# A change to a kernel

A Trainium2 kernel in raw Bass. Each change is traced through the code before it is run; then its result is given, and at the end why.

## The inputs

From the reference program:

~~~python
kernel_name = 'mk_adj_preln_d4_adj_r2_d8c0f4'
~~~

The reference program's inputs, by name, type and shape:

~~~text
x: float32 [4096, 256]
adj: int32 [4096, 4096]
L0_gnn_W: float32 [256, 256]
L0_gnn_a: float32 [512, 1]
L1_gnn_W_self: float32 [256, 256]
L1_gnn_b_self: float32 [256]
L1_gnn_W_nb: float32 [256, 256]
L1_gnn_b_nb: float32 [256]
L1_gnn_W_comb: float32 [512, 256]
L1_gnn_b_comb: float32 [256]
L2_gnn_W_w: float32 [256, 256]
L2_gnn_W_b: float32 [256]
L2_gnn_a: float32 [64, 1]
L3_gnn_W: float32 [256, 256]
L3_gnn_a1: float32 [256]
L3_gnn_a2: float32 [256]
~~~

## The kernel

This version passes the check below. Parts that the changes do not touch are left out, as marked.

~~~python
from contextlib import ExitStack
import numpy as np
import concourse.bass as bass
from concourse import mybir
ALU = mybir.AluOpType
ACT = mybir.ActivationFunctionType
AX = mybir.AxisListType
F32, BF16 = mybir.dt.float32, mybir.dt.bfloat16
I32, I16, U32 = mybir.dt.int32, mybir.dt.int16, mybir.dt.uint32
ds = bass.ds
P = 128
N = 4096
D = 256
T = N // P
JB = N // P
KC = D // P
# ... lines 17 to 23 stand in the diff
    def __init__(self, index, heads, bias):
        self.index, self.heads, self.bias = index, heads, bias
        self.att = heads > 0
        self.own = 0 if heads else D
        self.sums = heads * (D // heads + 1) if heads else D + 1
# ... lines 29 to 35 stand in the diff
        self.nc, self.name, self.all = nc, name, []
        self.apart = self.one("apart")
        self.vln = self.one("vln")
# ... lines 39 to 41 left out
        self.hT = self.one("hT")
        self.o_ps = self.one("o_ps")
        self.o = self.one("o")
# ... lines 45 to 50 stand in the diff
        return self.all[-1]
    def two(self, what):
        return [self.one(f"{what}{p}") for p in range(2)]
# ... lines 54 to 68 left out
        self.base = self.one("base")
# ... lines 70 to 83 left out
class LayerSems(Sems):
    def __init__(self, nc, name):
# ... lines 86 to 89 left out
        self.cs = self.one("cs")
        self.mx = self.one("mx")
        self.abps = self.one("abps")
        self.ab_cp = self.one("ab_cp")
        self.y = self.one("y")
        self.ye = self.one("ye")
        self.own_in = self.two("own_in")
        self.maskf_in = self.one("maskf_in")
        self.masks_in = self.one("masks_in")
        self.acc_done = self.two("acc_done")
        self.acc_free = self.two("acc_free")
        self.idx = self.two("idx")
        self.row_cp = self.two("row_cp")
# ... lines 103 to 108 stand in the diff
        self.e = self.two("e")
        self.pv = self.two("pv")
        self.row_in = self.two("row_in")
        self.by_pool = self.row_in
def build(nc, A, out):
    with ExitStack() as ctx:
        def sb(name, shape, dt=F32):
            return ctx.enter_context(nc.sbuf_tensor(name, shape, dt))
        table = [nc.dram_tensor(f"table{l.index}", [N, l.row], F32, kind="Internal").ap() for l in LAYERS]
        own_d = [A["x"]] + [nc.dram_tensor(f"own{l.index}", [N, D + l.own], F32, kind="Internal").ap()
                            for l in LAYERS[1:]]
        block_d = nc.dram_tensor("block_masks", [(T + 1) * MAXB * P, W], BF16, kind="Internal").ap()
        identf = sb("identf", [P, P])
        identb = sb("identb", [P, 4, P], BF16)
# ... lines 123 to 125 left out
        zrow = sb("zrow", [1, 512], BF16)
        wp = [sb(f"wp{l.index}", [P, KC, l.cols]) for l in LAYERS]
        brow = [sb(f"brow{l.index}", [1, l.cols]) if l.bias else None for l in LAYERS]
        raw = [sb(f"raw{i}", [P, KC, D]) for i in range(4)]
        rawT = [sb(f"rawT{i}", [P, KC, D]) for i in range(2)]
        comb = sb("comb", [P, 2 * KC, D])
        bcol = sb("bcol", [P, 2, KC])
# ... lines 133 to 139 stand in the diff
        nblk = sb("nblk", [1, 4], I32)
        arena = sb("arena", [P, 2, MAXB * 2 * ROW])
        flat = arena[:, :, :].rearrange("p a b -> p (a b)")
        at = [0]
        def carve(words, dt, pattern=None, **k):
            v = flat[:, at[0]:at[0] + words].bitcast(dt)
            at[0] += words
            return v.rearrange(pattern, **k) if pattern else v
        MT = P + 2
        maskN = [carve(N // 2, BF16) for _ in range(2)]
        maskT = [carve(JB * MT // 2, BF16, "p (b m) -> p b m", b=JB) for _ in range(2)]
        onehot = [carve(N // 2, BF16, "p (k b) -> p k b", b=JB) for _ in range(2)]
        slots = carve(N // 2, I16, "p (k b) -> p k b", b=JB)
        assert at[0] <= 2 * MAXB * 2 * ROW
        flag = sb("flag", [P, JB], BF16)
        cum = sb("cum", [P, JB])
        rank = sb("rank", [P, JB])
        rank16 = sb("rank16", [P, 2, JB], I16)
# ... lines 158 to 164 stand in the diff
        rowsc = [sb(f"rowsc{k}", [P, T * 8]) for k in range(2)]
        rows = [sb(f"rows_{c}", [P, ROW]) for c in range(2)]
        idx = [sb(f"idx_{c}", [P, 1], I32) for c in range(2)]
# ... lines 168 to 174 stand in the diff
        prob = [sb(f"prob_{c}", [P, 8, P]) for c in range(2)]
# ... lines 176 to 181 stand in the diff
        mhalf = sb("mhalf", [P, 1])
        rstd = sb("rstd", [P, 1])
        hc = sb("hc", [P, D])
# ... lines 185 to 188 left out
        bank = [ctx.enter_context(nc.psum_tensor(f"bank{i}", [P, 512], F32)) for i in range(8)]
        z = [bank[0:2], bank[2:4]]
        acc = bank[4:6]
        tpb, opb = bank[6], bank[7]
# ... lines 193 to 216 stand in the diff
            eng.sem_inc(S.apart, 1)
        def blocks_of(eng, t):
# ... lines 219 to 231 stand in the diff
                pool.wait_ge(S.vln, t * 3 + 3 + 1)
                nc.gpsimd.tensor_tensor(rstd[:, :], veps[:, :], mhalf[:, :], ALU.pow).then_inc(S.rstd, 1)
            return step
        def add_up(pool, S, l):
            def step(t, p, i):
                pool.wait_ge(S.o, t + 2)
                pool.wait_ge(S.hs, t + 2)
                nc.gpsimd.tensor_tensor(hsum[:, 0:l.sums], hsum[:, 0:l.sums], tab[p][:, 0:l.sums], ALU.add)\
                  .then_inc(S.hs, 1)
            return step
        def turn(pe, S):
            def step(t, p, i):
                pe.wait_ge(S.hc, t + 2)
                pe.wait_ge(S.hT, t + 1)
                for k in range(KC):
                    last = nc.tensor.transpose(tpb[:, k * P:(k + 1) * P], hc[:, k * P:(k + 1) * P], identf[:, :])
                last.then_inc(S.hT_ps, 1)
            return step
        def turn_out(act, S):
            def step(t, p, i):
                act.wait_ge(S.hT_ps, t + 2)
                act.wait_ge(S.o_ps, t + 1)
                nc.scalar.activation(hT[:, :, :].rearrange("p k i -> p (k i)"), tpb[:, 0:D], ACT.Relu)\
                  .then_inc(S.hT, 1)
            return step
        def project(pe, S, l):
            def step(t, p, i):
                pe.wait_ge(S.hT, t + 2)
                pe.wait_ge(S.o, t + 1)
                o = opb[:, 0:l.cols]
                for k in range(KC):
                    last = nc.tensor.matmul(o, hT[:, k, :], wp[l.index][:, k, :], start=(k == 0),
                                            stop=(k == KC - 1 and not l.bias))
                if l.bias:
                    last = nc.tensor.matmul(o, onesf[0:1, :], brow[l.index][:, :], start=False, stop=True)
                last.then_inc(S.o_ps, 1)
            return step
        def project_out(act, S, l):
            def step(t, p, i):
                H = l.heads
                act.wait_ge(S.o_ps, t + 2)
                act.wait_ge(S.st_tab[p], i * 16 + 1)
                if l.att:
                    F = D // H
                    dst = tab[p][:, 0:l.sums].rearrange("p (h f) -> p h f", h=H)[:, :, 0:F]
                    nc.scalar.copy(dst, opb[:, 0:D].rearrange("p (h f) -> p h f", h=H))
# ... lines 278 to 286 stand in the diff
                nc.vector.bn_stats(stats[:, :], xo[p][:, 0:D]).then_inc(S.vln, 1)
                dve.wait_ge(S.vln, t * 3 + 2)
                apart(dve, S)
                nc.vector.bn_aggr(mv[:, :], stats[:, :]).then_inc(S.vln, 1)
                dve.wait_ge(S.vln, t * 3 + 2 + 1)
                nc.vector.tensor_scalar(veps[:, :], mv[:, 1:2], EPS, None, ALU.add).then_inc(S.vln, 1)
            return step
        def center(dve, S):
            def step(t, p, i):
                dve.wait_ge(S.rstd, t + 2)
                dve.wait_ge(S.hT_ps, t + 1)
                nc.vector.tensor_scalar(hc[:, :], xo[p][:, 0:D], mv[:, 0:1], rstd[:, 0:1], ALU.subtract, ALU.mult)\
                  .then_inc(S.hc, 1)
            return step
        def listing(blk, S):
            @blk.sync
            def _(sp):
                def w_in(dst, src):
                    sp.dma_start(dst, src).then_inc(S.w_in, 16)
# ... lines 306 to 320 left out
                def x_tile(t, p, i):
                    sp.wait_ge(S.x_used[p], i + 1)
                    sp.dma_start(xo[p][:, 0:D], rows_of(A["x"], t)).then_inc(S.x_in[p], 16)
                def masks_out(t, p, i):
                    sp.wait_ge(S.base, t + 2)
                    first, count = blocks_of(sp, t)
                    with sp.Fori(0, count) as b:
                        g = first + b
                        for c in range(2):
                            sp.wait_ge(S.blk[c], g + 2)
# ... lines 331 to 337 stand in the diff
                for p in range(2):
                    sp.wait_ge(S.st_tab[p], 16 * T // 2 + 1)
            @blk.gpsimd
            def _(pool):
                nc.gpsimd.memset(identf[:, :], 0.0).then_inc(S.const, 1)
                nc.gpsimd.memset(upper[:, :], 1.0).then_inc(S.const, 1)
                nc.gpsimd.iota(slots, [[1, P], [0, JB]], base=0, channel_multiplier=0).then_inc(S.ident, 1)
                nc.gpsimd.iota(place32[:, :, 0], [[1, JB]], base=0, channel_multiplier=0).then_inc(S.ident, 1)
                nc.gpsimd.iota(place32[:, :, 1], [[0, JB]], base=0, channel_multiplier=1).then_inc(S.ident, 1)
                pool.wait_ge(S.const, 2 + 1)
                nc.gpsimd.affine_select(out=identf[:, :], in_=identf[:, :], compare_op=ALU.not_equal, fill=1.0,
                                        base=0, pattern=[[-1, P]], channel_multiplier=1).then_inc(S.ident, 1)
                nc.gpsimd.affine_select(out=upper[:, :], in_=upper[:, :], compare_op=ALU.is_ge, fill=0.0,
                                        base=0, pattern=[[1, P]], channel_multiplier=-1).then_inc(S.ident, 1)
                nc.gpsimd.memset(hsum[:, :], 0.0).then_inc(S.hs, 1)
                def adjacency(t, p, i):
                    pool.wait_ge(S.cnt[p], i + 1)
                    pool.dma_start(maskN[p], rows_of(A["adj"], t)).then_inc(S.mask_in[p], 16)
                tiles(pool, (adjacency, 2), (root(pool, S), -1), (add_up(pool, S, LAYERS[0]), -2))
                pool.wait_ge(S.base, T + 1)
            @blk.tensor
            def _(pe):
# ... lines 360 to 398 left out
                def ranks_of(t, p, i):
                    pe.wait_ge(S.flag, t + 2)
                    pe.wait_ge(S.base, t + 1)
# ... lines 402 to 404 left out
                def pick(t, p, i):
                    pe.wait_ge(S.base, t + 2)
                    first, count = blocks_of(pe, t)
# ... lines 408 to 422 left out
            def _(act):
                act.wait_ge(S.wset, 1 + 1)
                def keep_masks(t, p, i):
                    for q in range(4):
                        act.wait_ge(S.mt, t * 4 + q + 2)
                        nc.scalar.copy(maskT[p][:, 8 * q:8 * q + 8, 0:P], tb16[q % 2]).then_inc(S.mtc, 1)
                def block_masks(t, p, i):
                    act.wait_ge(S.base, t + 2)
                    first, count = blocks_of(act, t)
# ... lines 432 to 441 left out
            def _(dve):
                V = [0]
                def link(ins):
                    V[0] += 1
                    ins.then_inc(S.v, 1)
# ... lines 447 to 456 left out
                nc.vector.memset(none[0][:, :], 0.0).then_inc(S.ini, 1)
# ... lines 458 to 461 left out
                for i, dst in enumerate((rawT[0][:, :, :], rawT[1][:, :, :], wp[2][:, :, 0:D], wp[3][:, :, 0:D])):
                    dve.wait_ge(S.wt, i + 2)
                    ins = nc.vector.tensor_copy(dst, bank[i][:, :].rearrange("p (k n) -> p k n", k=KC))
                    if i < 2:
                        ins.then_inc(S.wtc, 1)
# ... lines 467 to 475 left out
                for l in (LAYERS[0], LAYERS[2], LAYERS[3]):
                    H, F = l.heads, D // l.heads
# ... lines 478 to 491 left out
                def ranking(t, p, i):
                    dve.wait_ge(S.pre, t + 2)
                    k = [0]
                    def step(ins):
                        k[0] += 1
                        ins.then_inc(S.rankv, 1)
                        dve.wait_ge(S.rankv, t * R + k[0] + 1)
# ... lines 499 to 510 left out
                    for c in range(2):
                        ins = nc.vector.tensor_scalar(rank16[:, c, :], rank[:, :], -2.0 * N - c * P, None, ALU.add)
                    ins.then_inc(S.base, 1)
                def columns(t, p, i):
                    dve.wait_ge(S.base, t + 2)
                    apart(dve, S)
                    first, count = blocks_of(dve, t)
                    with dve.Fori(0, count) as b:
# ... lines 519 to 529 left out
                        for c in range(2):
# ... lines 531 to 535 left out
                            nc.vector.tensor_tensor(index[:, ds(g * 2 + c, 1)], rank[:, c:c + 1],
                                                    picked[c][:, P + 1:P + 2], ALU.add).then_inc(S.indexed[c], 1)
# ... lines 538 to 540 left out
                def x_center(t, p, i):
                    center(dve, S)(t, p, i)
                    dve.wait_ge(S.hc, t + 2)
                    dve.sem_inc(S.x_used[p], 1)
                tiles(dve, (flags, 1), (x_stats, -1), (columns, 0), (ranking, 1), (x_center, -1))
# ... lines 546 to 570 stand in the diff
                    sp.dma_start(own[p][:, 0:D + l.own], rows_of(own_d[l.index], t)).then_inc(S.own_in[p], 16)
# ... lines 572 to 585 stand in the diff
                if nxt and nxt.att:
                    if l.att:
                        pool.wait_ge(S.cs_ps, 1 + 1)
                    nc.gpsimd.memset(hsum[:, :], 0.0).then_inc(S.hs, 1)
                def gather(c):
                    nc.gpsimd.indirect_dma_start(
                        rows[c][:, 0:l.row], None, table[l.index][:, :],
                        bass.IndirectOffsetOnAxis(idx[c][:, :].bitcast(U32), 0)).then_inc(S.row_in[c], 16)
                for c in range(2):
                    nc.gpsimd.tensor_copy(idx[c][:, :], index[:, c:c + 1]).then_inc(S.idx[c], 1)
# ... lines 596 to 603 stand in the diff
                            pool.wait_ge(S.row_cp[c], g + 2)
                            nc.gpsimd.tensor_copy(idx[c][:, :], index[:, ds(g * 2 + 2 + c, 1)]).then_inc(S.idx[c], 1)
                        for c in range(2):
                            pool.wait_ge(S.idx[c], g + 3)
                            if l.att:
# ... lines 609 to 618 stand in the diff
                        g = first + b
                        for c in range(2):
                            pool.wait_ge(S.t[c], g + 2)
                            sc = score[c][:, 0:l.heads, :]
# ... lines 623 to 634 stand in the diff
                    pool.wait_ge(S.row_in[c], total * 16 + 16)
                    apart(pool, S)
            @blk.tensor
            def _(pe):
                H = l.heads
# ... lines 640 to 648 stand in the diff
                    hb = min(H, 4)
                    with pe.Fori(0, count) as b:
                        g = first + b
                        for c in range(2):
                            pe.wait_ge(S.row_in[c], g * 16 + 16)
                            pe.wait_ge(S.zx[c], g + 1)
                            m = maskf[:, ds(b, 1), c * P:(c + 1) * P].rearrange("q a w -> q (a w)")
                            for h in range(0, H, 4):
                                o = z[c][h // 4]
                                nc.tensor.matmul(o[:, 0:hb * P], m,
                                                 identb[:, 0:hb, :].rearrange("p a b -> p (a b)"),
                                                 start=True, stop=False)
                                for k in range(hb):
                                    s = l.sums + h + k
                                    last_mm = nc.tensor.matmul(
# ... lines 664 to 675 stand in the diff
                            pe.wait_ge(S.e[c], g + 2)
                            pe.wait_ge(S.row_cp[c], g + 2)
                            for h in range(max(H, 1)):
                                r = arena[:, p, ds(b * (2 * ROW) + (c * ROW + h * F), F)]
                                wt = prob[c][:, h, :] if l.att else mask32[c][:, :]
# ... lines 681 to 687 stand in the diff
                                         stop=True).then_inc(S.acc_done[p], 1)
                def row_terms(t, p, i):
                    pe.wait_ge(S.ab[p], i + 2)
                    for v in range(2):
                        for h in range(H):
                            mm = nc.tensor.matmul(z[v][h // 4][:, (h % 4) * P:(h % 4 + 1) * P],
                                                  ab[p][:, v, h:h + 1].to_broadcast([P, P]), identf[:, :],
# ... lines 695 to 728 stand in the diff
                            nc.scalar.activation(prob[c][:, 0:H, :], score[c][:, 0:H, :], ACT.Exp)\
                              .then_inc(S.e[c], 1)
                def elu(t, p, i):
                    act.wait_ge(S.y, t + 2)
                    nc.scalar.activation(yneg[:, :], yneg[:, :], ACT.Exp).then_inc(S.ye, 1)
                def row_terms(t, p, i):
                    act.wait_ge(S.abps, t + 2)
                    for v in range(2):
                        for h in range(0, H, 4):
                            n = min(4, H)
# ... lines 739 to 753 stand in the diff
                H = l.heads
                for p in range(2):
                    ins = nc.vector.memset(tab[p][:, :], 1.0)
# ... lines 757 to 766 stand in the diff
                        ins.then_inc(S.mx, 1)
                        dve.wait_ge(S.mx, t * MX + k[0] + 1)
                    step(nc.vector.memset(scmax[p][:, 0:H, :], -BIG))
                    apart(dve, S)
                    with dve.Fori(0, count) as b:
                        g = first + b
                        for c in range(2):
                            dve.wait_ge(S.z[c], g + 2)
                            for h in range(0, H, 4):
                                n = min(4, H)
                                ins = nc.vector.tensor_reduce(
                                    scmax[p][:, h:h + n, ds(b * 2 + c, 1)],
                                    z[c][h // 4][:, 0:n * P].rearrange("p (h i) -> p h i", h=n), AX.X, ALU.max)
                            ins.then_inc(S.zx[c], 1)
                    for c in range(2):
                        dve.wait_ge(S.zx[c], first + count + 1)
                    zm, s, m = small[:, 0, 0:H], small[:, 1, 0:H], small[:, 2, 0:H]
                    step(nc.vector.tensor_reduce(zm, scmax[p][:, 0:H, :], AX.X, ALU.max))
                    dve.wait_ge(S.abps, t + 1)
# ... lines 786 to 800 stand in the diff
                        with dve.Fori(0, count) as b:
                            g = first + b
                            for c in range(2):
                                dve.wait_ge(S.row_cp[c], g + 2)
# ... lines 805 to 814 stand in the diff
                                                                         low[c][:, h, :], ALU.add, ALU.max)
                                ins.then_inc(S.t[c], 1)
                    else:
                        dve.wait_ge(S.masks_in, (first + count) * 16 + 1)
                        apart(dve, S)
                        with dve.Fori(0, count) as b:
                            g = first + b
                            for c in range(2):
                                dve.wait_ge(S.pv[c], g + 1)
                                m = masks[:, ds(b, 1), c * P:(c + 1) * P].rearrange("q a w -> q (a w)")
                                nc.vector.tensor_scalar(mask32[c][:, :], m, -1.0, None, ALU.is_gt).then_inc(S.e[c], 1)
                YD = (2, 2, 2, 1)[l.index]
                def link(ins, t, k):
                    ins.then_inc(S.yd, 1)
                    dve.wait_ge(S.yd, t * YD + k + 1)
                def divide(t, p, i):
                    dve.wait_ge(S.acc_done[p], i + 2)
                    if l.att:
                        F = D // H
# ... lines 834 to 836 left out
                        ins = nc.vector.tensor_tensor(yh, a[:, :, 0:F], den[:, 0:H].unsqueeze(2).to_broadcast([P, H, F]),
                                                      ALU.mult)
                        ins.then_inc(S.acc_free[p], 1)
# ... lines 840 to 842 left out
                    else:
                        link(nc.vector.tensor_scalar(den[:, 0:1], acc[p][:, D:D + 1], 1.0, None, ALU.max), t, 1)
                        link(nc.vector.reciprocal(den[:, 1:2], den[:, 0:1]), t, 2)
                        dve.wait_ge(S.own_in[p], 16 * (i + 1) + 1)
                        nc.vector.scalar_tensor_tensor(y[:, :], acc[p][:, 0:D], den[:, 1:2], own[p][:, D:2 * D],
                                                       ALU.mult, ALU.add).then_inc(S.acc_free[p], 1)
                def result(t, p, i):
                    x = own[p][:, 0:D]
                    xn = xo[p][:, 0:D]
                    dve.wait_ge(S.own_in[p], 16 * (i + 1) + 1)
                    dve.wait_ge(S.st_own[p], i * 16 + 1)
                    dve.wait_ge(S.acc_free[p], i + 2)
                    if l.index == 3:
                        nc.vector.tensor_tensor(xn, y[:, :], x, ALU.add).then_inc(S.xo[p], 1)
                    elif l.index == 1:
                        nc.vector.scalar_tensor_tensor(xn, y[:, :], 0.0, x, ALU.max, ALU.add)\
                          .then_inc(S.xo[p], 1)
                    else:
                        dve.wait_ge(S.ye, t + 2)
                        link(nc.vector.scalar_tensor_tensor(y[:, :], y[:, :], 0.0, yneg[:, :], ALU.max, ALU.add), t, 2)
                        nc.vector.scalar_tensor_tensor(xn, y[:, :], -1.0, x, ALU.add, ALU.add)\
                          .then_inc(S.xo[p], 1)
# ... lines 865 to 877 stand in the diff
                if s not in S.by_pool:
                    nc.gpsimd.sem_inc(s, 1)
# ... lines 880 to 885 left out
        for l in LAYERS:
            nxt = LAYERS[l.index + 1] if l.index < 3 else None
            phase(f"layer{l.index}_", lambda blk, S, l=l, nxt=nxt: layer(blk, l, nxt, S), LayerSems)
# ... lines 889 to 905 left out
~~~

## The check

Each version is built for the chip and then run in the instruction-level simulator with its race detector on. The run must end, and the outputs must be finite and agree with the reference within bounds. A version can fail by a data race, a semaphore race, a deadlock, NaN or inf, wrong values, a read of memory that it has not written, or a refusal by the build. The simulator fills memory that was never written with NaN and refuses most reads of bytes that still belong to an earlier tile. The race detector takes semaphore waits and drains, with what follows from them, as order. Queue order serves between TensorE's matmuls and transposes, except in the row-tile case below; on another engine it does not order a compute instruction's write after an earlier compute instruction's read, whatever the distance. It also counts as data races, when nothing orders them, two engines on one PSUM bank and 32-partition quadrant, reads included; two matmuls from different row tiles of one tiling mode into one bank and quadrant; and two Pool instructions in which different Q7 cores both read or both write the same 16 partitions, the cores being counted from each operand's start partition. A wait on an engine's compute instruction covers its earlier compute instructions. Most reads of SBUF or PSUM bytes last written under another tensor's name are refused, padding included.

## Change 1, to the kernel above

~~~diff
--- before.py
+++ after.py
@@ -17,7 +17,6 @@
 W = 2 * P
 MAXB = N // W
 BIG = 1e30
-FLOOR = -1e20
 SLOPE = 0.2
 EPS = 1e-5
 class Layer:
@@ -29,7 +28,8 @@
         self.row = self.sums + heads
         self.cols = 2 * D if not heads else D + 2 * heads
 LAYERS = [Layer(0, 1, False), Layer(1, 0, True), Layer(2, 8, True), Layer(3, 1, False)]
-ROW = max(l.row for l in LAYERS)
+BLOCKS = "blocks"
+ROW = max(l.row + l.heads for l in LAYERS)
 OWN = D + max(l.own for l in LAYERS)
 class Sems:
     def __init__(self, nc, name):
@@ -45,6 +45,7 @@
         self.hs = self.one("hs")
         self.st_tab = self.two("st_tab")
         self.st_own = self.two("st_own")
+        self.st_self = self.two("st_self")
         self.xo = self.two("xo")
     def one(self, what):
         self.all.append(self.nc.alloc_semaphore(name=self.name + what))
@@ -103,6 +104,7 @@
         self.z = self.two("z")
         self.zx = self.two("zx")
         self.ab = self.two("ab")
+        self.none = self.two("none")
         self.low = self.two("low")
         self.t = self.two("t")
         self.nm = self.two("nm")
@@ -133,7 +135,7 @@
         bcomb = sb("bcomb", [1, D])
         avec = [sb("avec0", [P, 2, D]), None, sb("avec2", [P, 2, 32]), sb("avec3", [P, 2, D])]
         prod = sb("prod", [P, D])
-        index = sb("index", [P, 2 * (T + 1) * MAXB], I32)
+        index = sb("index", [P, 2 * (T + 1) * MAXB + 4], I32)
         base = sb("base", [1, T + 2], I32)
         blocks = sb("blocks", [1, T], I32)
         nblkf = sb("nblkf", [1, 1])
@@ -158,7 +160,8 @@
         place32 = sb("place32", [P, JB, 2], I32)
         block = [sb(f"block{c}", [P, P], BF16) for c in range(2)]
         own = [sb(f"own_{p}", [P, OWN]) for p in range(2)]
-        xo = [sb(f"xo_{p}", [P, OWN]) for p in range(2)]
+        xo = [sb(f"xo_{p}", [P, D]) for p in range(2)]
+        selfp = [sb(f"selfp_{p}", [P, D]) for p in range(2)]
         tab = [sb(f"tab_{p}", [P, ROW]) for p in range(2)]
         maskf = sb("maskf", [P, MAXB, W], BF16)
         masks = sb("masks", [P, MAXB, W], BF16)
@@ -168,7 +171,7 @@
         scmax = [sb(f"scmax_{p}", [P, 8, 2 * MAXB]) for p in range(2)]
         small = sb("small", [P, 6, 8])
         ab = [sb(f"ab_{p}", [P, 2, 8]) for p in range(2)]
-        none = [sb(f"none_{p}", [P, P]) for p in range(2)]
+        none = [sb(f"none_{p}", [P, P], BF16) for p in range(2)]
         abB = [sb(f"abB_{p}", [P, 2, 8, P]) for p in range(2)]
         low = [sb(f"low_{c}", [P, 8, P]) for c in range(2)]
         score = [sb(f"score_{c}", [P, 8, P]) for c in range(2)]
@@ -176,6 +179,7 @@
         mask32 = [sb(f"mask32_{c}", [P, P]) for c in range(2)]
         hsum = sb("hsum", [P, ROW])
         csum = sb("csum", [P, ROW])
+        csb = sb("csb", [P, 3, ROW], BF16)
         stats = sb("stats", [P, 6])
         mv = sb("mv", [P, 2])
         veps = sb("veps", [P, 1])
@@ -193,24 +197,37 @@
         tb16 = [bank[i][:, :].bitcast(BF16).rearrange("p (b i) -> p b i", b=8) for i in range(2)]
         counts, ranks, picked = bank[4], bank[5], bank[2:4]
         def tiles(eng, *steps):
-            leads = [lead for _, lead in steps]
-            def run(t):
-                for step, lead in steps:
-                    if 0 <= t + lead < T:
-                        step(t + lead, (t + lead) % 2, (t + lead) // 2)
+            leads = [step[1] for step in steps]
+            marked = [step[1] for step in steps if BLOCKS in step]
+            def run(tile):
+                bases = {}
+                for lead in range(min(marked), max(marked) + 2) if marked else ():
+                    if tile(lead) or tile(lead - 1):
+                        at_ = tile(lead)[0] if tile(lead) else T
+                        bases[lead] = load(eng, base, at_, 0, T * MAXB)
+                for step in steps:
+                    where = tile(step[1])
+                    if where and BLOCKS in step:
+                        first = bases[step[1]]
+                        count = nc.s_assert_within(
+                            eng.snap(bases[step[1] + 1] - first), 1, MAXB,
+                            skip_runtime_bounds_check_because="4096 columns fill at most MAXB blocks")
+                        step[0](*where, first, count, bases[step[1] + 1])
+                    elif where:
+                        step[0](*where)
+            def fixed(t):
+                return lambda lead: (t + lead, (t + lead) % 2, (t + lead) // 2) if 0 <= t + lead < T else None
             lo = -min(leads + [0])
             lo += lo % 2
             hi = T - max(leads + [0])
             hi -= hi % 2
             for t in range(-max(leads), lo):
-                run(t)
+                run(fixed(t))
             with eng.Fori(0, (hi - lo) // 2) as j:
                 for q in range(2):
-                    for step, lead in steps:
-                        c = lo + q + lead
-                        step(j * 2 + c, c % 2, j + c // 2)
+                    run(lambda lead: (j * 2 + (lo + q + lead), (lo + q + lead) % 2, j + (lo + q + lead) // 2))
             for t in range(hi, T - min(leads)):
-                run(t)
+                run(fixed(t))
         def load(eng, tensor, at_, lo, hi):
             return eng.value_load(tensor[0:1, ds(at_, 1)], min_val=lo, max_val=hi)
         def apart(eng, S):
@@ -219,13 +236,15 @@
             return load(eng, base, t, 0, T * MAXB - 1), load(eng, blocks, t, 1, MAXB)
         def rows_of(ap, t):
             return ap[ds(t * P, P), :]
-        def stores(sp, S, l):
+        def ap_cols(ap, t, lo, hi):
+            return ap[ds(t * P, P), lo:hi]
+        def table_out(sp, S, l):
             def step(t, p, i):
                 sp.wait_ge(S.o, t + 2)
                 apart(sp, S)
                 sp.dma_start(rows_of(table[l.index], t), tab[p][:, 0:l.row]).then_inc(S.st_tab[p], 16)
-                if l.index:
-                    sp.dma_start(rows_of(own_d[l.index], t), xo[p][:, 0:D + l.own]).then_inc(S.st_own[p], 16)
+                if not l.att:
+                    sp.dma_start(ap_cols(own_d[l.index], t, D, 2 * D), selfp[p][:, :]).then_inc(S.st_self[p], 16)
             return step
         def root(pool, S):
             def step(t, p, i):
@@ -278,9 +297,9 @@
                     nc.scalar.copy(tab[p][:, l.sums:l.row], opb[:, D:D + H])
                     nc.scalar.copy(rowsc[l.index % 2][:, ds(t * H, H)], opb[:, D + H:D + 2 * H]).then_inc(S.o, 1)
                 else:
-                    act.wait_ge(S.st_own[p], i * 16 + 1)
+                    act.wait_ge(S.st_self[p], i * 16 + 1)
                     nc.scalar.copy(tab[p][:, 0:D], opb[:, 0:D])
-                    nc.scalar.copy(xo[p][:, D:2 * D], opb[:, D:2 * D]).then_inc(S.o, 1)
+                    nc.scalar.copy(selfp[p][:, :], opb[:, D:2 * D]).then_inc(S.o, 1)
             return step
         def stats_of(dve, S):
             def step(t, p, i):
@@ -331,7 +350,7 @@
                         for c in range(2):
                             sp.dma_start(block_d[ds(g * P, P), c * P:(c + 1) * P], block[c][:, :])\
                               .then_inc(S.blk_out, 16)
-                tiles(sp, (x_tile, 0), (stores(sp, S, LAYERS[0]), -2), (masks_out, 0))
+                tiles(sp, (x_tile, 0), (table_out(sp, S, LAYERS[0]), -2), (masks_out, 0))
                 total = load(sp, base, T, 1, T * MAXB)
                 sp.wait_ge(S.blk_out, total * 32 + 1)
                 apart(sp, S)
@@ -546,25 +565,21 @@
         def layer(blk, l, nxt, S):
             @blk.sync
             def _(sp):
-                def masks_in(t, into, sem):
-                    first, count = blocks_of(sp, t)
+                def masks_in(first, count, into, sem):
                     with sp.Fori(0, count) as b:
                         g = first + b
                         sp.dma_start(into[:, ds(b, 1), :].rearrange("q a w -> q (a w)"),
                                      block_d[ds(g * P, P), :]).then_inc(sem, 16)
-                def for_maxima(t, p, i):
-                    if l.att:
-                        before = load(sp, base, t, 0, T * MAXB)
-                        for c in range(2):
-                            sp.wait_ge(S.z[c], before + 1)
-                            apart(sp, S)
-                        masks_in(t, maskf, S.maskf_in)
-                def for_scores(t, p, i):
-                    before = load(sp, base, t, 0, T * MAXB)
+                def for_maxima(t, p, i, first, count, end):
                     for c in range(2):
-                        sp.wait_ge(S.nm[c] if l.att else S.e[c], before + 1)
+                        sp.wait_ge(S.z[c], first + 1)
                         apart(sp, S)
-                    masks_in(t, masks, S.masks_in)
+                    masks_in(first, count, maskf, S.maskf_in)
+                def for_scores(t, p, i, first, count, end):
+                    for c in range(2):
+                        sp.wait_ge(S.nm[c] if l.att else S.e[c], first + 1)
+                        apart(sp, S)
+                    masks_in(first, count, masks, S.masks_in)
                 def own_in(t, p, i):
                     sp.wait_ge(S.xo[p], i + 1)
                     apart(sp, S)
@@ -572,14 +587,17 @@
                 def result_out(t, p, i):
                     sp.wait_ge(S.xo[p], i + 2)
                     apart(sp, S)
-                    sp.dma_start(rows_of(out, t), xo[p][:, 0:D]).then_inc(S.st_own[p], 16)
-                if nxt:
-                    tiles(sp, (for_maxima, 2), (stores(sp, S, nxt), -2), (own_in, 1), (for_scores, 1))
-                else:
-                    tiles(sp, (for_maxima, 2), (own_in, 1), (result_out, -1), (for_scores, 1))
+                    sp.dma_start(ap_cols(own_d[nxt.index], t, 0, D) if nxt else rows_of(out, t), xo[p][:, :])\
+                      .then_inc(S.st_own[p], 16)
+                steps = [(table_out(sp, S, nxt), -3)] if nxt else []
+                if l.att:
+                    steps.append((for_maxima, 2, BLOCKS))
+                tiles(sp, *steps, (for_scores, 1, BLOCKS), (result_out, -1), (own_in, 1))
                 for p in range(2):
                     if nxt:
                         sp.wait_ge(S.st_tab[p], 16 * T // 2 + 1)
+                    if nxt and not nxt.att:
+                        sp.wait_ge(S.st_self[p], 16 * T // 2 + 1)
                     sp.wait_ge(S.st_own[p], 16 * T // 2 + 1)
             @blk.gpsimd
             def _(pool):
@@ -596,8 +614,7 @@
                 for c in range(2):
                     pool.wait_ge(S.idx[c], 1 + 1)
                     gather(c)
-                def next_rows(t, p, i):
-                    first, count = blocks_of(pool, t)
+                def next_rows(t, p, i, first, count, end):
                     with pool.Fori(0, count) as b:
                         g = first + b
                         for c in range(2):
@@ -609,11 +626,8 @@
                                 pool.wait_ge(S.z[c], g + 2)
                             apart(pool, S)
                             gather(c)
-                def mask_add(t, p, i):
-                    if not l.att:
-                        return
-                    first, count = blocks_of(pool, t)
-                    pool.wait_ge(S.masks_in, (first + count) * 16 + 1)
+                def mask_add(t, p, i, first, count, end):
+                    pool.wait_ge(S.masks_in, end * 16 + 1)
                     apart(pool, S)
                     with pool.Fori(0, count) as b:
                         g = first + b
@@ -623,12 +637,12 @@
                             m = masks[:, ds(b, 1), c * P:(c + 1) * P]
                             nc.gpsimd.tensor_tensor(sc, sc, m.to_broadcast([P, l.heads, P]), ALU.add)\
                               .then_inc(S.nm[c], 1)
-                steps = [(next_rows, 1)]
-                if nxt:
-                    steps.append((root(pool, S), -1))
-                steps.append((mask_add, 0))
+                steps = [(root(pool, S), -2)] if nxt else []
+                steps.append((next_rows, 1, BLOCKS))
                 if nxt and nxt.att:
-                    steps.append((add_up(pool, S, nxt), -2))
+                    steps.append((add_up(pool, S, nxt), -3))
+                if l.att:
+                    steps.append((mask_add, 0, BLOCKS))
                 tiles(pool, *steps)
                 total = load(pool, base, T, 1, T * MAXB)
                 for c in range(2):
@@ -640,10 +654,9 @@
                 if l.att:
                     nc.tensor.matmul(opb[:, 0:l.sums], onesf[:, :], hsum[:, 0:l.sums], start=True, stop=True)\
                       .then_inc(S.cs_ps, 1)
-                    pe.wait_ge(S.cs, 1 + 1)
-                def spread(t, p, i):
-                    first, count = blocks_of(pe, t)
-                    pe.wait_ge(S.maskf_in, (first + count) * 16 + 1)
+                    pe.wait_ge(S.cs, 6 + 1)
+                def spread(t, p, i, first, count, end):
+                    pe.wait_ge(S.maskf_in, end * 16 + 1)
                     pe.wait_ge(S.ab_cp, t + 1)
                     apart(pe, S)
                     hb = min(H, 4)
@@ -664,12 +677,16 @@
                                         o[:, k * P:(k + 1) * P], rows[c][:, s:s + 1].to_broadcast([P, P]),
                                         identf[:, :], start=False, stop=(k == hb - 1))
                             last_mm.then_inc(S.z[c], 1)
-                def weigh(t, p, i):
-                    first, count = blocks_of(pe, t)
+                def weigh(t, p, i, first, count, end):
                     a = acc[p]
                     F = D // H + 1 if H else l.row
                     pe.wait_ge(S.acc_free[p], i + 1)
-                    nc.tensor.matmul(a[:, 0:l.sums], zrow[:, 0:P], zrow[:, 0:l.sums], start=True, stop=False)
+                    if l.att:
+                        pe.wait_ge(S.none[p], i + 2)
+                        nc.tensor.matmul(a[:, 0:l.sums], none[p][:, :], csb[:, 0, 0:l.sums], start=True, stop=False)
+                        nc.tensor.matmul(a[:, 0:l.sums], none[p][:, :], csb[:, 1, 0:l.sums], start=False, stop=False)
+                    else:
+                        nc.tensor.matmul(a[:, 0:l.sums], zrow[:, 0:P], zrow[:, 0:l.sums], start=True, stop=False)
                     with pe.Fori(0, count) as b:
                         g = first + b
                         for c in range(2):
@@ -681,7 +698,7 @@
                                 mm = nc.tensor.matmul(a[:, h * F:(h + 1) * F], wt, r, start=False, stop=False)
                             mm.then_inc(S.pv[c], 1)
                     if l.att:
-                        nc.tensor.matmul(a[:, 0:l.sums], none[p][:, :], csum[:, 0:l.sums], start=False,
+                        nc.tensor.matmul(a[:, 0:l.sums], none[p][:, :], csb[:, 2, 0:l.sums], start=False,
                                          stop=True).then_inc(S.acc_done[p], 1)
                     else:
                         nc.tensor.matmul(a[:, 0:l.sums], zrow[:, 0:P], zrow[:, 0:l.sums], start=False,
@@ -695,34 +712,45 @@
                                                   start=(h % 4 == 0), stop=(h % 4 == 3 or h == H - 1),
                                                   skip_group_check=True)
                     mm.then_inc(S.abps, 1)
-                steps = [(spread, 1)] if l.att else []
+                steps = [(spread, 1, BLOCKS)] if l.att else []
+                if nxt:
+                    steps.append((turn(pe, S), -2))
+                if l.att:
+                    steps.append((row_terms, 1))
                 if nxt:
                     steps.append((project(pe, S, nxt), -2))
-                if l.att:
-                    steps.append((row_terms, 1))
-                steps.append((weigh, 0))
-                if nxt:
-                    steps.append((turn(pe, S), -1))
-                tiles(pe, *steps)
+                tiles(pe, *steps, (weigh, 0, BLOCKS))
             @blk.scalar
             def _(act):
                 H = l.heads
                 if nxt:
                     act.wait_ge(S.tabs, 1 + 1)
-                def keep(t, p, i):
-                    first, count = blocks_of(act, t)
+                def keep(t, p, i, first, count, end):
                     act.wait_ge(S.acc_done[p], i + 1)
                     apart(act, S)
                     with act.Fori(0, count) as b:
                         g = first + b
                         for c in range(2):
                             act.wait_ge(S.row_in[c], g * 16 + 16)
+                            if H > 1:
+                                nc.scalar.mul(arena[:, p, ds(b * (2 * ROW) + (c * ROW + l.row), H)],
+                                              rows[c][:, l.sums:l.row], SLOPE)
                             nc.scalar.copy(arena[:, p, ds(b * (2 * ROW) + c * ROW, l.row)],
                                            rows[c][:, 0:l.row]).then_inc(S.row_cp[c], 1)
-                def weights(t, p, i):
-                    first, count = blocks_of(act, t)
+                def weights(t, p, i, first, count, end):
+                    if H > 1:
+                        act.wait_ge(S.ab_cp, t + 2)
+                        apart(act, S)
                     with act.Fori(0, count) as b:
                         g = first + b
+                        for c in range(2 if H > 1 else 0):
+                            act.wait_ge(S.row_cp[c], g + 2)
+                            act.wait_ge(S.t[c], g + 1)
+                            for h in range(H):
+                                f2 = arena[:, p, ds(b * (2 * ROW) + (c * ROW + l.row + h), 1)]
+                                ins = nc.scalar.activation(low[c][:, h, :], abB[p][:, 1, h, :], ACT.Identity,
+                                                           bias=f2, scale=SLOPE)
+                            ins.then_inc(S.low[c], 1)
                         for c in range(2):
                             act.wait_ge(S.nm[c], g + 2)
                             act.wait_ge(S.pv[c], g + 1)
@@ -739,15 +767,15 @@
                             mm = nc.scalar.copy(abB[p][:, v, h:h + n, :].rearrange("p h i -> p (h i)"),
                                                 z[v][h // 4][:, 0:n * P])
                     mm.then_inc(S.ab_cp, 1)
-                steps = [(keep, 1)]
+                steps = [(keep, 1, BLOCKS)]
+                if l.index in (0, 2):
+                    steps.append((elu, -1))
+                if nxt:
+                    steps.append((turn_out(act, S), -2))
+                if l.att:
+                    steps += [(weights, 0, BLOCKS), (row_terms, 1)]
                 if nxt:
                     steps.append((project_out(act, S, nxt), -2))
-                if l.index in (0, 2):
-                    steps.append((elu, -1))
-                if l.att:
-                    steps += [(row_terms, 1), (weights, 0)]
-                if nxt:
-                    steps.append((turn_out(act, S), -1))
                 tiles(act, *steps)
             @blk.vector
             def _(dve):
@@ -757,10 +785,16 @@
                 ins.then_inc(S.tabs, 1)
                 if l.att:
                     dve.wait_ge(S.cs_ps, 1 + 1)
-                    nc.vector.tensor_copy(csum[:, 0:l.sums], opb[:, 0:l.sums]).then_inc(S.cs, 1)
-                MX = 7
-                def maxima(t, p, i):
-                    first, count = blocks_of(dve, t)
+                    c = csum[:, 0:l.sums]
+                    nc.vector.tensor_copy(c, opb[:, 0:l.sums]).then_inc(S.cs, 1)
+                    for k in range(3):
+                        dve.wait_ge(S.cs, 2 * k + 1 + 1)
+                        nc.vector.tensor_copy(csb[:, k, 0:l.sums], c).then_inc(S.cs, 1)
+                        if k < 2:
+                            dve.wait_ge(S.cs, 2 * k + 2 + 1)
+                            nc.vector.tensor_tensor(c, c, csb[:, k, 0:l.sums], ALU.subtract).then_inc(S.cs, 1)
+                MX = 5
+                def maxima(t, p, i, first, count, end):
                     k = [0]
                     def step(ins):
                         k[0] += 1
@@ -779,22 +813,21 @@
                                     z[c][h // 4][:, 0:n * P].rearrange("p (h i) -> p h i", h=n), AX.X, ALU.max)
                             ins.then_inc(S.zx[c], 1)
                     for c in range(2):
-                        dve.wait_ge(S.zx[c], first + count + 1)
+                        dve.wait_ge(S.zx[c], end + 1)
                     zm, s, m = small[:, 0, 0:H], small[:, 1, 0:H], small[:, 2, 0:H]
                     step(nc.vector.tensor_reduce(zm, scmax[p][:, 0:H, :], AX.X, ALU.max))
                     dve.wait_ge(S.abps, t + 1)
                     f1 = rowsc[l.index % 2][:, ds(t * H, H)]
                     step(nc.vector.tensor_tensor(s, f1, zm, ALU.add))
                     step(nc.vector.scalar_tensor_tensor(m, s, SLOPE, s, ALU.mult, ALU.max))
-                    step(nc.vector.tensor_scalar(s, m, FLOOR, None, ALU.max))
-                    nc.vector.tensor_tensor(ab[p][:, 0, 0:H], f1, s, ALU.subtract)
-                    step(nc.vector.scalar_tensor_tensor(ab[p][:, 1, 0:H], s, -1.0 / SLOPE, f1, ALU.mult, ALU.add))
+                    nc.vector.tensor_tensor(ab[p][:, 0, 0:H], f1, m, ALU.subtract)
+                    nc.vector.scalar_tensor_tensor(ab[p][:, 1, 0:H], m, -1.0 / SLOPE, f1, ALU.mult, ALU.add)\
+                      .then_inc(S.ab[p], 1)
                     step(nc.vector.tensor_scalar(small[:, 3, 0:1], zm[:, 0:1], -0.1 * BIG, None, ALU.is_lt))
                     assert k[0] == MX
-                    nc.vector.tensor_scalar(none[p][:, :], identf[:, :], small[:, 3, 0:1], None, ALU.mult)\
-                      .then_inc(S.ab[p], 1)
-                def scores(t, p, i):
-                    first, count = blocks_of(dve, t)
+                    nc.vector.tensor_scalar(none[p][:, :], identb[:, 0, :], small[:, 3, 0:1], None, ALU.mult)\
+                      .then_inc(S.none[p], 1)
+                def scores(t, p, i, first, count, end):
                     if l.att:
                         dve.wait_ge(S.ab_cp, t + 2)
                         apart(dve, S)
@@ -805,17 +838,16 @@
                                 dve.wait_ge(S.e[c], g + 1)
                                 f2 = [arena[:, p, ds(b * (2 * ROW) + (c * ROW + l.sums + h), 1)]
                                       for h in range(H)]
-                                for h in range(H):
-                                    ins = nc.vector.tensor_scalar(low[c][:, h, :], abB[p][:, 1, h, :], f2[h], SLOPE,
-                                                                  ALU.add, ALU.mult)
-                                ins.then_inc(S.low[c], 1)
+                                if H == 1:
+                                    nc.vector.tensor_scalar(low[c][:, 0, :], abB[p][:, 1, 0, :], f2[0], SLOPE,
+                                                            ALU.add, ALU.mult).then_inc(S.low[c], 1)
                                 dve.wait_ge(S.low[c], g + 2)
                                 for h in range(H):
                                     ins = nc.vector.scalar_tensor_tensor(score[c][:, h, :], abB[p][:, 0, h, :], f2[h],
                                                                          low[c][:, h, :], ALU.add, ALU.max)
                                 ins.then_inc(S.t[c], 1)
                     else:
-                        dve.wait_ge(S.masks_in, (first + count) * 16 + 1)
+                        dve.wait_ge(S.masks_in, end * 16 + 1)
                         apart(dve, S)
                         with dve.Fori(0, count) as b:
                             g = first + b
@@ -865,13 +897,11 @@
                     if nxt:
                         dve.wait_ge(S.xo[p], i + 2)
                         stats_of(dve, S)(t, p, i)
-                steps = [(divide, -1)]
+                steps = [(center(dve, S), -2)] if nxt else []
+                steps.append((divide, -1))
                 if l.att:
-                    steps.append((maxima, 1))
-                steps += [(result, -1), (scores, 0)]
-                if nxt:
-                    steps.append((center(dve, S), -1))
-                tiles(dve, *steps)
+                    steps.append((maxima, 1, BLOCKS))
+                tiles(dve, *steps, (scores, 0, BLOCKS), (result, -1))
         def phase(name, program, Sems):
             S = Sems(nc, name)
             for s in S.all:
~~~

### Trace

1. Hunks in order.
- FLOOR is removed. BLOCKS is added, and ROW becomes max(row + heads): 272 to 280 (layer 2: sums 264, row 272, plus 8).
- Semaphores st_self[2] and none[2] are added.
- index gains 4 columns; xo shrinks to D; selfp[2] and csb (bf16) are new; none becomes bf16.
- tiles loads base[t] and base[t+1] once per trip and passes first, count and end.
- stores splits into table_out and result_out; own_d is written by column halves.
- project_out writes selfp, guarded by st_self.
- SP, Pool, PE, ACT and DVE steps are reordered: center, turn, turn_out and root go to lead -2, table_out and add_up to -3.
- csum is split into three bf16 pieces, two of them added at the head of weigh.
- keep also stores SLOPE*f2; ACT makes low when H > 1.
- maxima loses a step (MX 5) and signals S.ab before S.none.

2. tiles. SP in layer 0 has leads -3, 2, 1, -1, 1, so lo = 4, hi = 30, and the prologue runs t = -2..3. At t = -2, range(1, 4): lead 1 is skipped, lead 2 loads base[0], lead 3 loads base[1]; for_maxima(0) uses keys 2 and 3. In the loop's last trip t = 29, and lead 3 is tile 32 = T, inside base's T + 2 entries. At t = 30, lead 1 is tile 31 and lead 2 falls to `else T`. For DVE in layer 1, lead 1 at t = 31 is base[32]. Every key used exists.

3. Bounds. `first` may now be 512, so g reaches 527. block_d has 33*16 blocks, so 527 fits. `index[:, ds(g * 2 + 2 + c, 1)]` reaches 1057 of 1060 columns. The real prefetch ends at 2*total + 1, at most 1025, inside the old size; what fills those columns is in lines left out.

4. Do new semaphores or space overflow? The printed semaphores come to about 55 per layer and 40 for the listing, across five phases more than the 256 on the core, of which some are reserved, so the earlier version must already return them between phases; four more fit. Space grows by about 3.4 KB: arena 2048, csb 1680, none -512, the rest small. The visible buffers add to roughly 198 KB against about 208 KiB, 15 KB clear.

5. own_d. In layer 0 (nxt = 1, own = D), result_out writes columns 0:D and table_out writes D:2D. The two are unordered but share no byte. own_in in layer 1 reads 512 columns after both end waits: st_own and st_self at 16*16 + 1. For nxt 2 and 3, own_d has D columns and only result_out writes. selfp is rewritten only after `act.wait_ge(S.st_self[p], i * 16 + 1)`.

6. Can xo or mv be overwritten under center? In iteration j DVE runs center(j-2), divide(j-1), maxima(j+1), scores(j), result(j-1), stats(j-1). mv is rewritten after `dve.wait_ge(S.xo[p], i + 2)`, a wait on a later DVE instruction, which covers center(j-2). xo of tile j-2 is rewritten by result(j) in iteration j+1, after center(j-1) waited `S.hT_ps, t + 1`; turn(j-2) had waited on hc of that tile. The SP read is held by st_own. rstd is rewritten by root(j-1) only after stats(j-1). All ordered.

7. tab against add_up on Pool: project_out(t+2) has no hs wait. Its input descends from root(t+2), in Pool iteration t+4, after add_up(t) in iteration t+3. A wait on an engine's compute instruction covers its earlier compute instructions, so that read is finished.

8. csb. S.cs counts copy 1, piece 2, subtract 3, piece 4, subtract 5, piece 6. DVE waits 2, 3, 4, 5, 6 and PE waits 7: exact. Each piece is read after its write, and opb is free for project by then. Three bf16 pieces keep about 24 bits. The first matmul of weigh has start=True over all l.sums columns, so it clears the bank's bits as the PSUM page of the Trainium skill describes; both later pieces accumulate.

9. none[p]. DVE writes tile t+2's in maxima in iteration t+1, after divide(t) waited acc_done for weigh(t), whose last matmul reads none[p]. PE waits `S.none[p], i + 2`. Between the ab writes and none, step(is_lt) waits, so small[:, 3] is ready. MX counts memset, reduce, add, slope, is_lt: 5. Listing line 457 memsets none[0], which is now bf16.

10. Does removing FLOOR give wrong values? A row with no neighbour has zm = -1e30, m = -2e29, ab0 = 2e29, ab1 = 1e30. Both branches give 2e29; with the -1e30 mask the score is -8e29, Exp gives 0, and csum supplies the row. Nothing overflows fp32, and 1e30*0 in row_terms is 0. Rows with neighbours had m above the floor.

11. low on ACT. keep writes the f2 copy at c*280 + 272..279, inside the slot, then the copy increments row_cp; weights waits row_cp g + 2, which covers the mul. low[c] is rewritten only after t[c] g + 1, the previous score read. The value is SLOPE*abB1 + SLOPE*f2, equal to the old form; a [128,1] bias is a form the ScalarE page of the Trainium skill gives. The slot's reuse in keep(t+2) follows acc_done of weigh(t), which follows e, nm, t and low. abB is rewritten by row_terms(j+2) after ACT waited nm of tile j, which follows both the ACT and the DVE reads. S.low has one incrementer per layer: DVE at H = 1, ACT at H = 8.

12. Is there a cycle? Iteration j: DVE center(j-2) needs root(j-2), first in Pool, which needs DVE iteration j-1. PE spread(j+1) needs maxima(j+1), after divide(j-1), whose weigh(j-1) ended PE iteration j-1. ACT keep(j+1) needs gathers, which need row_cp and z, both moving block by block. elu needs divide(j-1); turn_out needs turn, after spread. weights(j) feeds low to scores(j), and scores feeds mask_add(j), after next_rows(j+1) and add_up(j-3), whose o came in ACT iteration j-1. PE row_terms(j+1) needs ab; PE project(j-2) needs turn_out, which precedes weights. weigh(j) needs exp, then project_out needs project. SP's for_scores(j+1) waits mask_add(j), whose masks were loaded one trip earlier; result_out(j-1) follows scores(j); own_in(j+1) follows result(j-1). No edge runs back.

13. y: result now runs after scores, and divide(j) writes y next trip. The link wait in divide precedes that write (layer 3, YD = 1, link line left out) and covers the earlier read. DMA counts on masks_in: the next tile's loads start only after nm or e of the present one, so `end * 16 + 1` cannot be met early.

14. Weighing: no fault was reached. The riskiest new access is ACT's write of low[c] with dynamic bias from arena, closed by `act.wait_ge(S.t[c], g + 1)` and the row_cp wait. Residual doubt lies in the builder's handling of s_assert_within and of the listing's use of a bf16 none. The forecast is a pass.

Verdict before the run: it passes the check (chance of passing: 77 in 100).

### Result

The version passed the check.

## Why change 1 passed

A near version failed with a data race:

~~~text
RaceCondition: Single-core race (core 0)
READ(abB_1) without proper synchronization with prior op WRITE(abB_1) which is Activation instruction #2148, but this READ is only synchronized with Activation instructions through #2145.
Prior Instruction I-14214 : ACT TensorCopy out=[dt.float32@abB_1_set+1024:[[2048, 128], [1, 512]]] in=[dt.float32@bank2_set:[[512, 128], [1, 512]]] 
Current Instruction I-14262 : ACT Activation out=[dt.float32@low_0_set:[[1024, 128], [1, 128]]] in=[dt.float32@abB_1_set+1024:[[2048, 128], [1, 128]], dt.float32@arena_set:R[Activation_tmp_14260][[17920, 128], [1, 1]], 0.2, 0] func=ActivationFunctionType.Identity 
~~~

From that version to this one (the hunks that bear on the fault; 11 others are left out):

~~~diff
--- before.py
+++ after.py
@@ -738,8 +738,12 @@
                             nc.scalar.copy(arena[:, p, ds(b * (2 * ROW) + c * ROW, l.row)],
                                            rows[c][:, 0:l.row]).then_inc(S.row_cp[c], 1)
-                def weights(t, p, i, first, count):
+                def weights(t, p, i, first, count, end):
+                    if H > 1:
+                        act.wait_ge(S.ab_cp, t + 2)
+                        apart(act, S)
                     with act.Fori(0, count) as b:
                         g = first + b
                         for c in range(2 if H > 1 else 0):
+                            act.wait_ge(S.row_cp[c], g + 2)
                             act.wait_ge(S.t[c], g + 1)
                             for h in range(H):
~~~

The likeliest place to break was the read of `abB` that moved to ACT in `weights`. When `H > 1`, ACT writes `abB[p]` in `row_terms` at lead 1. One trip later it reads `abB[p][:, 1, h, :]` to make `low`, on the same queue.

The near version had only `act.wait_ge(S.t[c], g + 1)` before that read. At a tile's first block this stands for the previous tile's scores, so it says nothing of the new `abB`. The message names this pair: ACT TensorCopy I-14214 writes `abB_1_set+1024` (the v = 1 half, heads 0 to 3), and Activation I-14262 reads it into `low_0`. The read was synchronized only through #2145, and the write is #2148.

This version adds `act.wait_ge(S.ab_cp, t + 2)`, met only after that tile's last copy increments `ab_cp`. `scores` has the same wait, but on DVE, so it does not order ACT's first read. The deciding rule comes from the message: ACT's queue order does not order this read after its own write.

The added `row_cp` wait likely guards the arena bias in the same way; that pair alone was not run. Passing `end` carries the same value as `first + count` and is no fix.

On a chip. No chip run of this version is shown, and a pass in the simulator leaves that open.

The trace in hindsight. Right by an incomplete reason. Step 11 decided the `low` path: it covered the arena bias, the reuse of `low` and the later rewrite of `abB`, but not ACT's read after its own `abB` write. It never cited the `ab_cp` wait in `weights`. Step 14 repeats the gap by naming only the `t` and `row_cp` waits.

Step 1 is false in "maxima loses a step (MX 5)": MX falls from 7 to 5, two steps, as step 9's count of five agrees.

Step 4's 198 KB counts printed buffers only, so its 15 KB clear leaves out the buffers on left-out lines; its count of listing semaphores and their reuse between phases rested on left-out lines or a guess; step 13's `link` rested on a left-out line. The pass settles the doubts over `s_assert_within` and the bf16 `none` for the build and the simulator only.

To carry over. When a computation moves to the engine that also produces its input, check that a wait or an explicit drain on this engine itself covers the producer's completion before the first read. A wait on the old consumer's engine alone, or on the previous block's semaphore value when the work that raised it had not waited for the producer, does not cover it.
